# A change to a kernel

A Trainium2 kernel in raw Bass. Each change is traced through the code before it is run; then its result is given, and at the end why.

## The inputs

From the reference program:

~~~python
kernel_name = 'mk_conv_attn_hybrid_d2_conv_nhwc256_r2_33e697'
~~~

The reference program's inputs, by name, type and shape:

~~~text
x: float32 [4, 32, 32, 128]
L0_conv_W_up: float32 [512, 128]
L0_conv_conv_w: float32 [256, 1, 4]
L0_conv_conv_b: float32 [256]
L0_conv_Wq: float32 [64, 4, 4]
L0_conv_Wk: float32 [64, 4, 4]
L0_conv_Wv: float32 [64, 4, 4]
L0_conv_W_i: float32 [8, 768]
L0_conv_b_i: float32 [8]
L0_conv_W_f: float32 [8, 768]
L0_conv_b_f: float32 [8]
L0_conv_norm_w: float32 [256]
L0_conv_skip: float32 [256]
L0_conv_W_down: float32 [128, 256]
L1_attn_fc_w: float32 [128, 128]
L1_attn_fc_b: float32 [128]
L1_attn_score_w: float32 [128]
L1_ffn_Wr: float32 [128, 8]
L1_ffn_br: float32 [8]
L1_ffn_ln_g: float32 [8, 128]
L1_ffn_ln_b: float32 [8, 128]
L1_ffn_W1: float32 [8, 128, 512]
L1_ffn_b1: float32 [8, 512]
L1_ffn_W2: float32 [8, 512, 128]
L1_ffn_b2: float32 [8, 128]
~~~

## The kernel

This version passes the check below. Parts that the changes do not touch are left out, as marked.

~~~python
from contextlib import ExitStack
import concourse.bass as bass
from concourse import mybir
ALU = mybir.AluOpType
ACT = mybir.ActivationFunctionType
AX = mybir.AxisListType
F32 = mybir.dt.float32
BF16 = mybir.dt.bfloat16
I32 = mybir.dt.int32
U32 = mybir.dt.uint32
P = 128
B = 4
C = 128
S = 1024
T = S // P
N = B * P
TOK = B * S
INNER = 256
HALVES = INNER // P
NH = 8
DH = INNER // NH
HPH = NH // HALVES
DE = DH + 1
BH = B * NH
# ... lines 25 to 43 left out
def bc(ap, axis, n):
    shape = list(ap.shape)
    shape.insert(axis, n)
    return ap.unsqueeze(axis).broadcast_to(shape)
class Ring:
# ... lines 49 to 51 left out
    ORDER = ([(n, "next") for n in NEXT_X]
             + [(n, "late") for n in ("y0", "y1", "down0", "down1", "hnT", "fc", "score")]
             + [("z0", "now"), ("z1", "now")] + [(n, "next") for n in NEXT_K]
             + [("tT", "late"), ("logit", "late")] + [(n, "next") for n in NEXT_U] + [("count", "late")])
# ... lines 56 to 61 stand in the diff
        self.base["end"] = self.base["last"] + len(self.names["last"])
        assert prologue % 2 == 0 and len(self.names["first"]) % 2 == 0 and self.per % 2 == 0
    def pick(self, *stages):
        return [n for n, stage in self.ORDER if stage in stages]
    def use(self, t, name):
        kind = {0: "first", T - 1: "last", T: "end"}.get(t, "middle") if isinstance(t, int) else "middle"
        n = self.base[kind] + self.names[kind].index(name)
        return n % 2, (n // 2 + (t - 1) * (self.per // 2) if kind == "middle" else n // 2)
def block_kernel(nc, a, out):
    ctx = ExitStack()
    with ctx:
# ... lines 73 to 77 left out
        def sem(name):
            if name not in sems:
                sems[name] = ctx.enter_context(nc.semaphore(name))
            return sems[name]
        xs = nc.dram_tensor("expert_rows", [E * REGION + ROWS, XW], F32).ap()
        y2 = nc.dram_tensor("expert_out", [2 * TOK, C], F32).ap()
# ... lines 84 to 90 left out
        before = sb("before", [P, P], BF16)
        ones_b = sb("ones_b", [P, P], BF16)
        headmask = sb("headmask", [P, HPH, DE])
        pick = sb("pick", [96, NH, B], BF16)
        neghead = sb("neghead", [96, NH], BF16)
# ... lines 96 to 103 left out
        hsum = sb("hsum", [96, NH], BF16)
# ... lines 105 to 111 left out
        wgT = sb("wgT", [P, 6, 2 * NH])
        kg = sb("kg", [P, HALVES, P + 2 * NH])
        mg = sb("mg", [P, HALVES, 2 * NH])
# ... lines 115 to 129 left out
        x_tok = sb("x_tok", [P, B, T, C])
        xT = sb("xT", [C, B, S])
# ... lines 132 to 142 left out
        qT = sb("qT", [P, HALVES, B, P])
        qpT = sb("qpT", [P, HALVES, B, P])
        kT = sb("kT", [P, HALVES, B, P])
        ktok = sb("ktok", [P, B, INNER])
        vext = sb("vext", [P, B, NH, DE])
        vs = sb("vs", [P, B, NH, DE])
        gates = sb("gates", [P, 2, B, NH])
# ... lines 150 to 163 left out
        gtok = sb("gtok", [P, 2, B, NH])
# ... lines 165 to 167 left out
        KV = sb("KV", [P, HALVES * B, HPH * DE])
        KVm = sb("KVm", [P, HALVES * B, HPH * DE])
# ... lines 170 to 176 left out
        hn = sb("hn", [P, B, NH, DH])
# ... lines 178 to 229 left out
        def over(buf, lo, *shape):
            flat = buf[:] if len(buf.shape) == 2 else buf[:].rearrange(
                {3: "p a b -> p (a b)", 4: "p a b c -> p (a b c)", 5: "p a b c d -> p (a b c d)"}[len(buf.shape)])
            n = 1
            for d in shape[1:]:
                n *= d
            v = flat[0:shape[0], lo:lo + n]
            if len(shape) == 3:
                return v.rearrange("p (a b) -> p a b", a=shape[1])
            if len(shape) == 4:
                return v.rearrange("p (a b c) -> p a b c", a=shape[1], b=shape[2])
            return v
        wup_n = over(hn, 0, P, 4, C)
        wdn_n = over(hn, 4 * C, C, INNER)
        fcw_n = over(hn, 4 * C + INNER, C, C)
        bdT = over(dd, 0, P, 3, HALVES, P)
        wg_n = over(dsq, 0, 2 * NH, 3 * INNER)
        lngb_n = over(dsq, 3 * INNER, 2 * E, C)
        b1n = over(xrow, 0, E, F)
        bparts = over(xrow.bitcast(BF16), 2 * F, E, 3, C)
        past = over(qT, 0, 1, MOE_TILES, E)
        ina = over(kT, 0, 1, MOE_TILES, E)
        rowt = over(cacc, 0, 1, MOE_TILES, E)
        xin = [over(vs, 0, P, 4, SUBS, XW), over(vext, 0, P, 4, SUBS, XW)]
        hidT = [over(sz, 0, P, FK, ROWS), over(sx, 0, P, FK, ROWS)]
        yout = over(yT, 0, P, OUTS, SUBS, C)
# ... lines 256 to 263 stand in the diff
        pO = [pb(f"pO{i}", [P, 512]) for i in range(2)]
        PRO = ([f"x{i}" for i in range(8)] + ["wup", "wdn", "fcw", "bd0", "bd1", "gate", "lnT"]
               + ["gmean", "gvar", "geffx", "geffm"] + ["b1"]
               + Ring.NEXT_X + Ring.NEXT_K + Ring.NEXT_U)
        ring = Ring(len(PRO))
        def use(t, name):
            if t is None:
                n = PRO.index(name)
                return n % 2, n // 2
            return ring.use(t, name)
        def claim(eng, t, name):
            bank, n = use(t, name)
            if not (isinstance(n, int) and n == 0):
                eng.wait_ge(sem(f"general{bank}_read"), n)
            return pG[bank], sem(f"general{bank}_written")
        def arrived(eng, t, name):
            bank, n = use(t, name)
            eng.wait_ge(sem(f"general{bank}_written"), n + 1)
            return pG[bank], sem(f"general{bank}_read")
# ... lines 283 to 285 left out
        def wait_apart(eng, semaphore, value):
            eng.wait_ge(semaphore, value)
            if not isinstance(value, int):
# ... lines 289 to 298 left out
        def _(sp):
            for b in range(B):
                for h in range(2):
                    sp.dma_start(x_tok[:, b, 4 * h:4 * h + 4, :],
                                 x_d[b, 512 * h:512 * h + 512, :].rearrange("(t p) c -> p t c", p=P)
                                 ).then_inc(sem(f"x_loaded{b}{h}"), 16)
            with nc.allow_non_contiguous_dma(reason="small weights, once"):
# ... lines 306 to 318 left out
                ] + [(bif[NH * b:NH * b + NH, k:k + 1], g(("L0_conv_b_i", "L0_conv_b_f")[k], "(h a) -> h a", a=1))
                     for b in range(B) for k in range(2)]:
                    sp.dma_start(dst, src).then_inc(sem("vectors_loaded"), 16)
            sp.dma_start(w1[:, :, :], a["L1_ffn_W1"].rearrange("e d f -> d e f")).then_inc(sem("w1_loaded"), 16)
            for e in range(E):
                sp.dma_start(w2[:, e, :, :], a["L1_ffn_W2"][e].rearrange("(k p) d -> p k d", p=P)
                             ).then_inc(sem("w2_loaded"), 16)
            sp.wait_ge(sem("bparts_made"), 1)
            for k in range(3):
                sp.dma_start(b2p[k:k + 1, :, :], bparts[:, k:k + 1, :]).then_inc(sem("b2p_made"), 16)
            sp.wait_ge(sem("tails_known"), 1)
            sp.wait_ge(sem("pool_tables_made"), 1)
            for e in range(E):
                row = sp.value_load(tailrow[0:1, e:e + 1], min_val=0, max_val=E * REGION - ROWS)
                sp.dma_start(xs[bass.ds(row, ROWS), :].rearrange("(j p) c -> p j c", p=P), bc(tail[:, :], 1, SUBS)
                             ).then_inc(sem("tails_written"), 16)
            sp.dma_start(xs[E * REGION:E * REGION + ROWS, :].rearrange("(j p) c -> p j c", p=P),
                         bc(tail[:, :], 1, SUBS)).then_inc(sem("tails_written"), 16)
            sp.wait_ge(sem("tails_written"), 16 * (E + 1))
            for k in range(2):
                for b in range(B):
                    sp.wait_ge(sem(f"scattered{k}{b}"), 16 * T)
            sp.wait_ge(sem("table_made"), 1)
            def load(i, u):
                row = sp.value_load(firstrow[0:1, bass.ds(i, 1)], min_val=0, max_val=E * REGION)
                sp.dma_start(xin[u // 4][:, u % 4], xs[bass.ds(row, ROWS), :].rearrange("(j p) c -> p j c", p=P)
# ... lines 345 to 347 left out
            with sp.Fori(1, ROUNDS) as r:
                for u in range(UNROLL):
                    sp.wait_ge(sem(f"y_sent{u}"), 16 * SUBS * r)
                    load(r * UNROLL + u, u)
# ... lines 352 to 361 stand in the diff
                for dst, src in [
                    (wup_n[:, :, :], g("L0_conv_W_up", "(o p) c -> p o c", p=P)),
                    (wdn_n[:, :], g("L0_conv_W_down")),
                    (fcw_n[:, :], g("L1_attn_fc_w")),
# ... lines 366 to 368 left out
                    (wg_n[0:NH, :], g("L0_conv_W_i")),
                    (wg_n[NH:2 * NH, :], g("L0_conv_W_f")),
                ]:
                    act.dma_start(dst, src).then_inc(sem("matrices_loaded"), 16)
            for i in range(8):
                bank, read = arrived(act, None, f"x{i}")
                nc.scalar.activation(xT[:, i // 2, 512 * (i % 2):512 * (i % 2) + 512], bank[:, :],
                                     ACT.Copy).then_inc(read, 1)
            bank, read = arrived(act, None, "wup")
            nc.scalar.activation(wupT[:, :, :].rearrange("p o c -> p (o c)"), bank[:, :], ACT.Copy).then_inc(read, 1)
            bank, read = arrived(act, None, "wdn")
            nc.scalar.activation(wdnT[:, :, :].rearrange("p o c -> p (o c)"), bank[:, 0:256],
                                 ACT.Copy).then_inc(read, 1)
            bank, read = arrived(act, None, "fcw")
# ... lines 383 to 392 left out
            def xm_copy(t, src):
                for f in range(HALVES):
                    bank, read = arrived(act, src, f"xm{f}")
# ... lines 396 to 398 left out
            def qkv(t, src):
                for b in range(B):
                    bank, read = arrived(act, src, f"k{b}")
                    if b == 0 and not (isinstance(t, int) and t == 0):
                        act.wait_ge(sem("state_summed"), t)
                    nc.scalar.activation(ktok[:, b, :].rearrange("p (f c) -> p f c", f=2),
# ... lines 405 to 409 left out
                    bank, read = arrived(act, src, f"v{b}")
                    nc.scalar.activation(vext[:, b, :, 0:DH], bank[:, 0:INNER].rearrange("p (h d) -> p h d", h=NH),
                                         ACT.Copy).then_inc(read, 1)
            def qkv2(t, src):
                bank, read = arrived(act, src, "gateT")
# ... lines 415 to 424 left out
                for n, (name, dst) in enumerate([("q0", qT[:, 0]), ("q1", qT[:, 1]), ("kT0", kT[:, 0]), ("kT1", kT[:, 1])]):
                    bank, read = arrived(act, src, name)
                    nc.scalar.activation(dst.rearrange("p b i -> p (b i)"), bank[:, :], ACT.Copy,
                                         scale=DH ** -0.5 if n < 2 else 1.0).then_inc(read, 1)
            def qkv3(t, src):
# ... lines 430 to 437 left out
                bank, read = arrived(act, src, "gtok")
                if not (isinstance(t, int) and t == 0):
                    act.wait_ge(sem("norm_taken"), 2 * t)
                nc.scalar.activation(gtok[:, 0].rearrange("p b h -> p (b h)"), bank[:, 0:BH],
                                     ACT.Copy).then_inc(sem("gscale_ready"), 1)
                nc.scalar.activation(gtok[:, 1].rearrange("p b h -> p (b h)"), bank[:, BH:2 * BH],
                                     ACT.Copy).then_inc(read, 1)
            def exps(t, h):
                act.wait_ge(sem("exponents_ready"), NH * t + h + 1)
                if not (isinstance(t, int) and t == 0 and h < 2):
                    act.wait_ge(sem("weighted"), NH * t + h - 1)
                nc.scalar.activation(D[:, h % 2].rearrange("p b i -> p (b i)"), pA[h % 2][:, :], ACT.Exp
                                     ).then_inc(sem("decay_ready"), 1)
            def out_copy(t, f):
                act.wait_ge(sem("half_ready"), 2 * t + f + 1)
                if not (isinstance(t, int) and t == 0):
# ... lines 454 to 457 left out
            def attn1(t, s):
                bank, read = arrived(act, t, "hnT")
                nc.scalar.activation(hnmT[:, :, :].rearrange("p b i -> p (b i)"), bank[:, :], ACT.Copy
                                     ).then_inc(read, 1)
            def attn1b(t, s):
                bank, read = arrived(act, t, "fc")
# ... lines 464 to 468 left out
            def attn3(t, s):
                bank, read = arrived(act, t, "tT")
                nc.scalar.activation(xtT[:, :, :].rearrange("p b i -> p (b i)"), bank[:, :], ACT.Copy
                                     ).then_inc(read, 1)
            def attn4(t, s):
                act.wait_ge(sem("pex_ready"), s + 1)
                nc.scalar.activation(pex[:, :, :], pex[:, :, :], ACT.Exp).then_inc(sem("pex_exp"), 1)
# ... lines 476 to 481 left out
            def silu_z(t):
                for f in range(HALVES):
                    bank, read = arrived(act, t, f"z{f}")
                    nc.scalar.activation(sz[:, f].rearrange("p b i -> p (b i)"), bank[:, :], ACT.Silu
                                         ).then_inc(read, 1)
            def step(t):
                first, last = (isinstance(t, int) and t == 0), (isinstance(t, int) and t == T - 1)
# ... lines 489 to 497 left out
                if not first:
                    attn1(t, t - 1)
                exps(t, 6)
                if not first:
# ... lines 502 to 507 left out
                if not first:
# ... lines 509 to 513 left out
                if not first:
# ... lines 515 to 517 left out
                if not first:
                    attn4(t, t - 1)
# ... lines 520 to 524 left out
            attn4(T, T - 1)
            def gelu(r, u):
                i = UNROLL * r + u
                act.wait_ge(sem("weights2_ready"), i + 1)
                if not (isinstance(r, int) and r == 0 and u < 2):
# ... lines 530 to 542 left out
            for t in range(T):
                act.wait_ge(sem("sum_done"), t + 1)
                act.dma_start(out_d[:, t * P:(t + 1) * P, :].rearrange("b p c -> p b c"),
                              x_tok[:, :, t, :]).then_inc(sem("stored"), 16)
            act.wait_ge(sem("stored"), 16 * T)
        @block.tensor
        def _(pe):
            mm, tr = nc.tensor.matmul, nc.tensor.transpose
            pe.wait_ge(sem("ident_made"), 1)
            for i in range(8):
                bank, written = claim(pe, None, f"x{i}")
                pe.wait_ge(sem(f"x_loaded{i // 2}{i % 2}"), 16)
                for j in range(4):
                    last = tr(bank[:, P * j:P * j + P], x_tok[:, i // 2, 4 * (i % 2) + j, :], ident[:, :])
                last.then_inc(written, 1)
            bank, written = claim(pe, None, "wup")
# ... lines 559 to 562 left out
            bank, written = claim(pe, None, "wdn")
# ... lines 564 to 566 left out
            bank, written = claim(pe, None, "fcw")
            tr(bank[:, 0:C], fcw_n[:, :], ident[:, :]).then_inc(written, 1)
            pe.wait_ge(sem("bdT_made"), 6)
            for f in range(HALVES):
                bank, written = claim(pe, None, f"bd{f}")
# ... lines 572 to 574 left out
            bank, written = claim(pe, None, "gate")
# ... lines 576 to 578 left out
            bank, written = claim(pe, None, "lnT")
            pe.wait_ge(sem("vectors_loaded"), 16 * 20)
            tr(bank[:, 0:2 * E], lngb_n[:, :], ident[0:16, 0:16]).then_inc(written, 1)
            bank, written = claim(pe, None, "gmean")
            pe.wait_ge(sem("gstats_done"), B)
            mm(bank[:, 0:B], avg4[:, :], gmv[:, :, 0], start=True, stop=True).then_inc(written, 1)
            bank, written = claim(pe, None, "gvar")
            pe.wait_ge(sem("gvar_in"), 1)
            mm(bank[:, 0:B], avg4[:, :], gv[:, :], start=True, stop=True).then_inc(written, 1)
            bank, written = claim(pe, None, "geffx")
            taken(pe, None, "gate")
# ... lines 590 to 593 left out
            bank, written = claim(pe, None, "geffm")
# ... lines 595 to 597 left out
            bank, written = claim(pe, None, "b1")
# ... lines 599 to 601 left out
            def up(t, src, lo, names):
                for f in range(HALVES):
                    bank, written = claim(pe, src, names[f])
                    if isinstance(t, int):
                        rhs = xT[:, :, P * t:P * t + P]
                    else:
                        rhs = xT[:, :, bass.ds(t * P, P)]
                    mm(bank[:, :], wupT[:, lo + f, :], rhs, start=True, stop=True).then_inc(written, 1)
            def qkv(t, src):
# ... lines 611 to 613 left out
                for b in range(B):
                    bank, written = claim(pe, src, f"k{b}")
# ... lines 616 to 622 left out
                    bank, written = claim(pe, src, f"v{b}")
# ... lines 624 to 626 left out
            def qkv2(t, src):
                bank, written = claim(pe, src, "gateT")
# ... lines 629 to 631 left out
                for w, names in ((0, ("q0", "q1")), (1, ("kT0", "kT1"))):
                    for f in range(HALVES):
                        bank, written = claim(pe, src, names[f])
                        mm(bank[:, :], bd[:, w, f, :], xact[:, f].rearrange("p b i -> p (b i)"),
                           start=True, stop=True).then_inc(written, 1)
            def qkv3(t, src):
                for f in range(HALVES):
                    bank, written = claim(pe, src, f"uq{f}")
# ... lines 640 to 643 left out
                bank, written = claim(pe, src, "gtok")
# ... lines 645 to 648 left out
            def head(t, h):
                f, q = h // HPH, DH * (h % HPH)
                if not (isinstance(t, int) and t == 0 and h < 2):
                    pe.wait_ge(sem("decay_ready"), NH * t + h - 1)
                A = pA[h % 2]
                mm(A[:, :], parts[:, 0, :], bc(pick[:, h, :], 2, P), start=True, stop=False)
# ... lines 655 to 657 left out
                if not (isinstance(t, int) and t == 0 and h < 2):
                    pe.wait_ge(sem("weighted"), NH * t + h - 1)
                for b in range(B):
                    last = mm(pS[h % 2][:, P * b:P * b + P], kT[q:q + DH, f, b, :], qT[q:q + DH, f, b, :],
                              start=True, stop=True)
                last.then_inc(sem("scores_ready"), 1)
            def from_state(t, f):
                if not (isinstance(t, int) and t == 0 and f == 0):
                    pe.wait_ge(sem("half_copied"), 4 * t + 2 * f)
                for b in range(B):
                    mm(pO[b // 2][:, (b % 2) * HPH * DE:(b % 2 + 1) * HPH * DE], qpT[:, f, b, :],
                       KVm[:, f * B + b, :], start=(b % 2 == 0), stop=False, skip_group_check=True)
            def values(t, h):
                pe.wait_ge(sem("weighted"), NH * t + h + 1)
# ... lines 672 to 677 left out
            def state(t):
                pe.wait_ge(sem("vs_ready"), t + 1)
                for b in range(B):
                    bank = (pA + pS)[b]
                    for f in range(HALVES):
                        last = mm(bank[:, f * HPH * DE:(f + 1) * HPH * DE], ktok[:, b, P * f:P * f + P],
                                  vs[:, b, HPH * f:HPH * f + HPH, :].rearrange("p h d -> p (h d)"),
                                  start=True, stop=True)
                last.then_inc(sem("state_summed"), 1)
            def attn1(t, s):
                bank, written = claim(pe, t, "hnT")
# ... lines 689 to 692 left out
            def attn1b(t, s):
                bank, written = claim(pe, t, "fc")
# ... lines 695 to 697 left out
            def attn2(t, s):
                bank, written = claim(pe, t, "score")
                taken(pe, t, "fc")
# ... lines 701 to 703 left out
            def attn3(t, s):
                bank, written = claim(pe, t, "tT")
# ... lines 706 to 708 left out
                last.then_inc(written, 1)
            def attn3b(t, s):
                bank, written = claim(pe, t, "logit")
                taken(pe, t, "tT")
# ... lines 713 to 720 stand in the diff
                for b in range(B):
                    for b2 in range(b + 1, B):
                        mm(bank[:, E * b2:E * b2 + E], ones_b[:, :], selb[:, b, :], start=False, stop=False,
                           skip_group_check=True)
                    last = mm(bank[:, B * E:B * E + E], ones_b[:, :], selb[:, b, :], start=False, stop=(b == B - 1),
                              skip_group_check=True)
                last.then_inc(written, 1)
            def turn_heads(t, s):
                for f in range(HALVES):
                    bank, written = claim(pe, t, f"y{f}")
                    pe.wait_ge(sem("hn_ready"), 2 * s + f + 1)
                    for b in range(B):
                        last = tr(bank[:, P * b:P * b + P],
                                  hn[:, b, HPH * f:HPH * f + HPH, :].rearrange("p h d -> p (h d)"), ident[:, :])
                    last.then_inc(written, 1)
            def down(t, s):
                for k in range(2):
                    bank, written = claim(pe, t, f"down{k}")
# ... lines 739 to 751 left out
            def begin(t):
                pe.wait_ge(sem("parts_ready"), t + 1)
                if not (isinstance(t, int) and t == 0):
                    pe.wait_ge(sem("state_taken"), HALVES * B * t)
                head(t, 0)
            def step(t):
                first, last = (isinstance(t, int) and t == 0), (isinstance(t, int) and t == T - 1)
                if first:
# ... lines 760 to 764 left out
                pe.wait_ge(sem("state_ready"), t + 1)
# ... lines 766 to 769 left out
                if not first:
# ... lines 771 to 773 left out
                if not first:
# ... lines 775 to 780 left out
                if not first:
# ... lines 782 to 784 left out
                if not first:
                    attn1b(t, t - 1)
                head(t, 7)
                values(t, 6)
                if not first:
# ... lines 790 to 798 stand in the diff
                    attn3(t, t - 1)
                    attn3b(t, t - 1)
                if not last:
# ... lines 802 to 814 stand in the diff
            attn4(T, T - 1)
            def turn_in(r, u):
                pe.wait_ge(sem(f"rows_loaded{u}"), 16 * (r + 1))
                if not (isinstance(r, int) and r == 0 and u < 2):
# ... lines 819 to 822 left out
            def hidden(r, u):
                i = UNROLL * r + u
                pe.wait_ge(sem("inputs_ready"), i + 1)
                if not (isinstance(r, int) and r == 0 and u < 2):
# ... lines 827 to 833 left out
            def result(r, u):
                i = UNROLL * r + u
                pe.wait_ge(sem("gelu_done"), i + 1)
                if not (isinstance(r, int) and r == 0 and u < 2):
# ... lines 838 to 845 left out
            def round_(r, more):
                for u in range(UNROLL):
# ... lines 848 to 854 left out
                    elif not (isinstance(r, int) and r == 0):
# ... lines 856 to 864 left out
        def _(dve):
# ... lines 866 to 874 left out
            chain(v.memset(KV[:, :, :], 0.0))
            chain(v.memset(mhalf[:, :], -0.5))
            chain(v.memset(eones[:, :], 1.0))
            v.memset(KVm[:, :, :], 0.0).then_inc(sem("state_ready"), 1)
            for i in range(8):
                bank, n = use(None, f"x{i}")
                dve.wait_ge(sem(f"general{bank}_read"), n + 1)
                v.bn_stats(gst[:, i // 2, i % 2, :], xT[:, i // 2, 512 * (i % 2):512 * (i % 2) + 512]
# ... lines 883 to 888 left out
            for w in range(3):
                for f in range(HALVES):
                    v.tensor_tensor(bdT[:, w, f, :].rearrange("p (n d) -> p n d", d=4),
                                    block4[:, :].rearrange("p (n d) -> p n d", d=4),
                                    bc(wqkv_n[:, w, f, :], 1, 32), ALU.mult).then_inc(sem("bdT_made"), 1)
            for f in range(HALVES):
                bank, read = arrived(dve, None, f"bd{f}")
                v.tensor_copy(bd[:, :, f, :], bank[:, 0:3 * P].rearrange("p (w c) -> p w c", w=3)).then_inc(read, 1)
            bank, read = arrived(dve, None, "gate")
            v.tensor_copy(wgT[:, :, :].rearrange("p j g -> p (j g)"), bank[:, 0:96]).then_inc(read, 1)
            bank, read = arrived(dve, None, "lnT")
            v.tensor_copy(lngbT[:, :], bank[:, 0:2 * E]).then_inc(read, 1)
            bank, read = arrived(dve, None, "gmean")
# ... lines 902 to 906 left out
            bank, read = arrived(dve, None, "gvar")
            v.tensor_scalar(gr[:, :], bank[:, 0:B], GN_EPS, None, ALU.add).then_inc(read, 1)
            dve.wait_ge(sem("gr_done"), 1)
            for b in range(B):
                v.tensor_scalar(xT[:, b, :], xT[:, b, :], gm[:, b:b + 1], gr[:, b:b + 1], ALU.subtract, ALU.mult
                                ).then_inc(sem("xn_ready"), 1)
            bank, read = arrived(dve, None, "geffx")
            chain(v.tensor_copy(kg[:, 0, P:P + 16], bank[:, 0:16]))
            v.tensor_copy(kg[:, 1, 0:16], bank[:, 16:32]).then_inc(read, 1)
            bank, read = arrived(dve, None, "geffm")
# ... lines 917 to 922 left out
            bank, read = arrived(dve, None, "b1")
# ... lines 924 to 930 left out
            def halo(t, f):
                if isinstance(t, int) and t == 0:
                    v.memset(xm[:, f, :, 0:CONV - 1], 0.0).then_inc(sem("halo_moved"), 1)
                else:
                    dve.wait_ge(sem("conv_done"), 2 * t - 1 + f)
                    v.tensor_copy(xm[:, f, :, 0:CONV - 1], xm[:, f, :, P:P + CONV - 1]).then_inc(sem("halo_moved"), 1)
            def conv(t, src, halves=range(HALVES)):
                for f in halves:
                    dve.wait_ge(sem("tap0_done"), 2 * t + f + 1)
                    for k in range(1, CONV):
                        if k > 1:
                            dve.wait_ge(sem("tap_done"), (2 * t + f) * (CONV - 2) + k - 1)
                        v.scalar_tensor_tensor(cacc[:, f], xm[:, f, :, k:k + P], convw[:, f, k:k + 1], cacc[:, f],
                                               ALU.mult, ALU.add
                                               ).then_inc(sem("tap_done" if k < CONV - 1 else "conv_done"), 1)
            def gate(t, src):
                taken(dve, src, "gateT")
                if isinstance(t, int) and t == 0:
                    v.memset(rcar[:, 0:1], NEG).then_inc(sem("gate_chain"), 1)
                else:
                    v.tensor_copy(rcar[:, 0:1], gc[:, 1, P - 1:P]).then_inc(sem("gate_chain"), 1)
                v.tensor_scalar(fmin[:, :], gpre[:, 1, :], 0.0, None, ALU.min
                                ).then_inc(sem("gate_chain"), 1)
                dve.wait_ge(sem("fln_done"), t + 1)
                dve.wait_ge(sem("gate_chain"), 10 * t + 2)
                v.tensor_tensor_scan(lc[:, :], fmin[:, :], fabs[:, :], lcar[:, 0:1], ALU.add, ALU.subtract
                                     ).then_inc(sem("gate_chain"), 1)
                dve.wait_ge(sem("gate_chain"), 10 * t + 3)
                v.tensor_copy(lcar[:, :], lc[:, P - 1:P]).then_inc(sem("gate_chain"), 1)
                v.tensor_tensor(gc[:, 0, :], gpre[:, 0, :], lc[:, :], ALU.subtract).then_inc(sem("g_done"), 1)
                dve.wait_ge(sem("g_done"), t + 1)
                dve.wait_ge(sem("gate_chain"), 10 * t + 4)
                v.tensor_tensor_scan(gc[:, 1, :], gc[:, 0, :], gc[:, 0, :], rcar[:, 0:1], ALU.max, ALU.max
                                     ).then_inc(sem("c_ready"), 1)
                dve.wait_ge(sem("c_ready"), t + 1)
                v.tensor_scalar(rcar[:, 1:2], gc[:, 1, P - 1:P], -1.0, None, ALU.mult).then_inc(sem("r_end_ready"), 1)
                v.tensor_tensor(fmin[:, :], lc[:, :], gc[:, 1, :], ALU.add).then_inc(sem("m_ready"), 1)
                v.tensor_copy(parts[0:BH], gc[:, :, :]).then_inc(sem("gate_chain"), 1)
                dve.wait_ge(sem("gate_chain"), 10 * t + 5)
                v.tensor_tensor(r1[:, :, :], gc[:, :, :], parts[0:BH], ALU.subtract).then_inc(sem("gate_chain"), 1)
                dve.wait_ge(sem("gate_chain"), 10 * t + 6)
                v.tensor_copy(parts[BH:2 * BH], r1[:, :, :]).then_inc(sem("gate_chain"), 1)
                v.tensor_copy(gmid[:, :, :], r1[:, :, :]).then_inc(sem("gate_chain"), 1)
                dve.wait_ge(sem("gate_chain"), 10 * t + 8)
                v.tensor_tensor(r2[:, :, :], r1[:, :, :], gmid[:, :, :], ALU.subtract).then_inc(sem("gate_chain"), 1)
                dve.wait_ge(sem("gate_chain"), 10 * t + 9)
                v.tensor_copy(parts[2 * BH:3 * BH], r2[:, :, :]).then_inc(sem("gate_chain"), 1)
                dve.wait_ge(sem("gate_chain"), 10 * t + 10)
                v.tensor_tensor(cexp[:, :, :], bc(parts[:, 1, :], 1, B), bc(ofbatch[:, :], 2, P), ALU.mult
                                ).then_inc(sem("parts_ready"), 1)
            def qprime(t, src):
                for f in range(HALVES):
                    bank, read = arrived(dve, src, f"uq{f}")
                    taken(dve, src, f"q{f}")
                    v.tensor_tensor(qpT[:, f].rearrange("p b i -> p (b i)"), qT[:, f].rearrange("p b i -> p (b i)"),
                                    bank[:, :], ALU.mult).then_inc(sem("qp_ready"), 1)
                    v.tensor_copy(decay[:, f, :], bank[:, :].rearrange("p (b i) -> p b i", b=B)[:, :, P - 1]
                                  ).then_inc(read, 1)
            def weigh(t, h):
                dve.wait_ge(sem("decay_ready"), NH * t + h + 1)
                dve.wait_ge(sem("scores_ready"), NH * t + h + 1)
                v.tensor_tensor(PT[:, h % 2].rearrange("p b i -> p (b i)"), pS[h % 2][:, :],
                                D[:, h % 2].rearrange("p b i -> p (b i)"), ALU.mult).then_inc(sem("weighted"), 1)
            def new_state(t):
                dve.wait_ge(sem("state_summed"), t + 1)
                for b in range(B):
                    for f in range(HALVES):
                        v.scalar_tensor_tensor(KV[:, f * B + b, :], KV[:, f * B + b, :], decay[:, f, b:b + 1],
                                               (pA + pS)[b][:, f * HPH * DE:(f + 1) * HPH * DE],
                                               ALU.mult, ALU.add).then_inc(sem("state_taken"), 1)
            def norm_a(t, f):
# ... lines 1002 to 1015 left out
                v.tensor_tensor(dd[:, f].rearrange("p b h d -> p (b h) d"), num.rearrange("p b h d -> p (b h) d"),
                                bc(mu[:, f].rearrange("p b h -> p (b h)"), 2, DH), ALU.subtract
                                ).then_inc(sem("norm_read"), 1)
            def norm_b(t, f):
                dve.wait_ge(sem("dsq_done"), 2 * t + f + 1)
                v.tensor_reduce(var[:, f], dsq[:, f], AX.X, ALU.add).then_inc(sem("norm_chain"), 1)
                dve.wait_ge(sem("norm_chain"), 8 * (2 * t + f) + 6)
                v.tensor_tensor(var[:, f], var[:, f], rr[:, f], ALU.mult).then_inc(sem("norm_chain"), 1)
                dve.wait_ge(sem("norm_chain"), 8 * (2 * t + f) + 7)
                v.tensor_tensor(var[:, f], var[:, f], rr[:, f], ALU.mult).then_inc(sem("norm_chain"), 1)
                dve.wait_ge(sem("norm_chain"), 8 * (2 * t + f) + 8)
                v.tensor_scalar(var[:, f], var[:, f], 1.0 / DH, LN_EPS, ALU.mult, ALU.add).then_inc(sem("var_c"), 1)
            def norm2(t, f):
# ... lines 1029 to 1031 left out
                v.tensor_tensor(hn[:, :, HPH * f:HPH * f + HPH, :], dd[:, f], bc(rr[:, f], 3, DH), ALU.mult
                                ).then_inc(sem("hn_ready"), 1)
            def gated(t, s, f):
                bank, read = arrived(dve, t, f"y{f}")
# ... lines 1036 to 1041 left out
            def row(t, b):
                if isinstance(t, int):
                    return x_tok[:, b, t, :]
                return x_tok[:, b, bass.ds(t, 1), :].rearrange("p a c -> p (a c)")
            def xtok(t, k):
                if isinstance(t, int):
                    return x_tok[:, 2 * k:2 * k + 2, t, :]
                return x_tok[:, 2 * k:2 * k + 2, bass.ds(t, 1), :].rearrange("p b a c -> p b (a c)")
            def residual(t, s):
                for k in range(2):
                    bank, read = arrived(dve, t, f"down{k}")
# ... lines 1053 to 1068 left out
            def attn2(t, s):
                bank, read = arrived(dve, t, "score")
# ... lines 1071 to 1075 left out
                v.tensor_tensor(wat[:, :, :], bc(esc[:, :], 1, B), bc(emax[:, :], 2, B), ALU.subtract
# ... lines 1077 to 1079 left out
            def attn3(t, s):
# ... lines 1081 to 1087 left out
                v.tensor_tensor(wat[:, :, :], wat[:, :, :], bc(wsum[:, :], 2, B), ALU.mult).then_inc(sem("softmax_chain"), 1)
# ... lines 1089 to 1104 left out
            def attn4(t, s):
                dve.wait_ge(sem("rs3_ready"), s + 1)
                for b in range(B):
                    v.tensor_scalar(xt[:, b, :], row(s, b), mv3[:, b, 0:1], rs3[:, b:b + 1], ALU.subtract,
                                    ALU.mult).then_inc(sem("xt_ready"), 1)
                v.tensor_tensor(v2[:, :], rs3[:, :], rs3[:, :], ALU.mult).then_inc(sem("variance_chain"), 1)
                dve.wait_ge(sem("variance_chain"), 2 * s + 1)
                v.tensor_tensor(v2[:, :], v2[:, :], mv3[:, :, 1], ALU.mult).then_inc(sem("variance_chain"), 1)
                dve.wait_ge(sem("variance_chain"), 2 * s + 2)
                v.tensor_scalar(v2[:, :], v2[:, :], LN_EPS, None, ALU.add).then_inc(sem("v2_ready"), 1)
            def attn5(t, s):
                bank, read = arrived(dve, t, "logit")
                v.tensor_tensor(lg[:, :, :], bank[:, 0:B * E].rearrange("p (b e) -> p b e", b=B), bc(brb[:, :], 1, B),
                                ALU.add).then_inc(read, 1)
                taken(dve, t, "logit")
                v.tensor_reduce(lmax[:, :], lg[:, :, :], AX.X, ALU.max).then_inc(sem("rank_chain"), 1)
                other = bc(lg[:, :, :], 2, E)
                own = bc(lg[:, :, :], 3, E)
                v.tensor_tensor(cmp[:, :, :, :], other, own, ALU.is_gt).then_inc(sem("rank_chain"), 1)
                v.tensor_tensor(ceq[:, :, :, :], other, own, ALU.is_equal).then_inc(sem("rank_chain"), 1)
                dve.wait_ge(sem("rank_chain"), 6 * s + 1)
                v.tensor_tensor(pex[:, :, :], lg[:, :, :], bc(lmax[:, :], 2, E), ALU.subtract
                                ).then_inc(sem("pex_ready"), 1)
                dve.wait_ge(sem("rank_chain"), 6 * s + 3)
                v.tensor_tensor(ceq[:, :, :, :].rearrange("p b e f -> p b (e f)"),
                                ceq[:, :, :, :].rearrange("p b e f -> p b (e f)"),
                                bc(lower8[:, :, :].rearrange("p e f -> p (e f)"), 1, B), ALU.mult
                                ).then_inc(sem("rank_chain"), 1)
                dve.wait_ge(sem("rank_chain"), 6 * s + 4)
                v.tensor_tensor(cmp[:, :, :, :], cmp[:, :, :, :], ceq[:, :, :, :], ALU.add).then_inc(sem("rank_chain"), 1)
                dve.wait_ge(sem("rank_chain"), 6 * s + 5)
                v.tensor_reduce(rank[:, :, :], cmp[:, :, :, :], AX.X, ALU.add).then_inc(sem("rank_chain"), 1)
                dve.wait_ge(sem("rank_chain"), 6 * s + 6)
# ... lines 1138 to 1145 stand in the diff
                v.tensor_tensor(offs[:, :], offs[:, :], bank[:, B * E:B * E + E], ALU.add).then_inc(read, 1)
                dve.wait_ge(sem("pex_exp"), s + 1)
                dve.wait_ge(sem("oh_done"), 2 * s + 2)
                v.tensor_tensor(tmpk[:, :, :, :].rearrange("p k b e -> p k (b e)"),
                                oh[:, :, :, :].rearrange("p k b e -> p k (b e)"),
                                bc(pex[:, :, :].rearrange("p b e -> p (b e)"), 1, 2), ALU.mult
# ... lines 1152 to 1158 left out
                if not (isinstance(s, int) and s == 0):
# ... lines 1160 to 1163 left out
                v.tensor_tensor(xrow[:, :, :, C].rearrange("p b k -> p k b"), wk[:, :, :], bc(wks[:, :], 1, 2),
# ... lines 1165 to 1169 left out
                for b in range(B):
                    v.tensor_scalar(xrow[:, b, :, 0:C], bc(xt[:, b, :], 1, 2), rs4[:, b:b + 1], None, ALU.mult
                                    ).then_inc(sem("row_part"), 1)
                v.tensor_tensor(tmpk[:, :, :, :].rearrange("p k b e -> p k (b e)"),
                                oh[:, :, :, :].rearrange("p k b e -> p k (b e)"),
                                bc(pos[:, :, :].rearrange("p b e -> p (b e)"), 1, 2), ALU.mult
# ... lines 1176 to 1181 left out
            for f in range(HALVES):
                halo(0, f)
            conv(0, None)
            for f in range(HALVES):
                halo(1, f)
            gate(0, None)
            qprime(0, None)
            dve.wait_ge(sem("b2p_made"), 48)
            chain(v.tensor_copy(offs[:, :], region0[:, :]))
            def step(t):
                first, last = (isinstance(t, int) and t == 0), (isinstance(t, int) and t == T - 1)
                weigh(t, 0)
                if not first:
                    norm2(t - 1, 0)
                    norm2(t - 1, 1)
                weigh(t, 1)
                weigh(t, 2)
                if not first:
# ... lines 1200 to 1214 stand in the diff
                weigh(t, 6)
                norm_a(t, 0)
                weigh(t, 7)
# ... lines 1218 to 1234 stand in the diff
            between(dve, step)
            for f in range(HALVES):
                norm2(T - 1, f)
            for f in range(HALVES):
# ... lines 1239 to 1244 stand in the diff
            attn5(T, T - 1)
            attn6(T, T - 1)
            taken(dve, T, "count")
            chain(v.tensor_copy(tailrow[:, :], offs[0:1, :]))
# ... lines 1249 to 1255 left out
            tile_i = bc(til[:, :], 2, E)
            chain(v.tensor_tensor(past[:, :, :], bc(tend[:, :], 1, MOE_TILES), tile_i, ALU.is_le))
# ... lines 1258 to 1260 left out
            chain(v.tensor_tensor(ina[:, :, :], bc(tbeg[:, :], 1, MOE_TILES), tile_i, ALU.is_le))
            chain(v.tensor_tensor(ina[:, :, :], ina[:, :, :], past[:, :, :], ALU.subtract))
            chain(v.tensor_tensor(rowt[:, :, :], tile_i, bc(tbeg[:, :], 1, MOE_TILES), ALU.subtract))
            chain(v.tensor_scalar(rowt[:, :, :], rowt[:, :, :], float(ROWS), None, ALU.mult))
            chain(v.tensor_tensor(rowt[:, :, :], rowt[:, :, :], bc(region0[0:1, :], 1, MOE_TILES), ALU.add))
# ... lines 1266 to 1282 left out
            def y_out(r, u):
                i = UNROLL * r + u
                dve.wait_ge(sem("result_ready"), i + 1)
                if not (isinstance(r, int) and r == 0 and u < OUTS):
# ... lines 1287 to 1291 left out
            def round_(r, more):
                packed = dve.value_load(ahead[0:1, bass.ds(r, 1)], min_val=0, max_val=E ** UNROLL - 1)
                for u in range(UNROLL):
# ... lines 1295 to 1301 left out
                    elif not (isinstance(r, int) and r == 0):
# ... lines 1303 to 1305 left out
            chain(v.tensor_tensor(digits[:, :, :], shifted, bc(power[:, :], 1, ROUNDS), ALU.mult))
# ... lines 1307 to 1312 left out
                inputs(0, u, dve.value_load(texi[0:1, u:u + 1], min_val=0, max_val=E - 1))
            round_(0, True)
            with dve.Fori(1, ROUNDS - 1) as r:
                round_(r, True)
# ... lines 1317 to 1327 stand in the diff
            g = nc.gpsimd
            made = [0]
            def chain(ins):
                made[0] += 1
# ... lines 1332 to 1348 left out
            chain(g.memset(headmask[:, :, :], 1.0))
            hm = headmask[:, :, :]
# ... lines 1351 to 1353 left out
            for k in range(3):
                chain(select(pick[BH * k:BH * k + BH, :, :], [[1, NH], [NH, B]], ALU.not_equal, 1.0, 0, -1))
            chain(g.memset(spread[:, :, :, :, :], 0.0))
            for f in range(HALVES):
                chain(select(spread[:, f], [[NH, B], [1, HPH], [0, DH]], ALU.not_equal, 1.0, HPH * f, -1))
# ... lines 1359 to 1363 left out
            for h in range(2, NH):
# ... lines 1365 to 1383 left out
            def values_scaled(t):
                w = gtok[:, 0].rearrange("p b h -> p (b h)")
                g.tensor_tensor(vs[:, :, :, :].rearrange("p b h d -> p (b h) d"),
                                vext[:, :, :, :].rearrange("p b h d -> p (b h) d"), bc(w, 2, DE), ALU.mult
                                ).then_inc(sem("vs_ready"), 1)
# ... lines 1389 to 1392 left out
            def rsqrt(ap, n, ready, count, done):
                pool.wait_ge(sem(ready), count)
                g.tensor_tensor(ap, ap, mhalf[:, 0:n], ALU.pow).then_inc(sem(done), 1)
            def scatter(s):
                wait_apart(pool, sem("slots_ready"), s + 1)
                wait_apart(pool, sem("row_part"), (2 + B) * (s + 1))
                for k in range(2):
                    for b in range(B):
                        g.indirect_dma_start(
                            xs, bass.IndirectOffsetOnAxis(slot[:, k, b:b + 1].bitcast(U32), 0), xrow[:, b, k, :], None
                        ).then_inc(sem(f"scattered{k}{b}"), 16)
            def late(s):
                rsqrt(rs3[:, :], B, "var3_ready", s + 1, "rs3_ready")
            def late2(s):
                pool.wait_ge(sem("v2_ready"), s + 1)
                g.tensor_tensor(rs4[:, :], v2[:, :], mhalf[:, 0:B], ALU.pow).then_inc(sem("rs4_ready"), 1)
            def head_rstd(t, f):
                rsqrt(var[:, f].rearrange("p b h -> p (b h)"), B * HPH, "var_c", 2 * t + f + 1, "rstd_ready")
# ... lines 1411 to 1419 stand in the diff
                for f in range(HALVES):
                    g.tensor_scalar(sx[:, f], xact[:, f], vecs[:, 2, f:f + 1], 0.0, ALU.mult, ALU.add
                                    ).then_inc(sem("sx_ready" if f else "sx_half"), 1)
                if not first:
# ... lines 1424 to 1436 stand in the diff
                    scatter(t - 1)
# ... lines 1438 to 1443 stand in the diff
                wait_apart(pool, sem("y_weighted"), UNROLL * r + u + 1)
                for j in range(SUBS):
                    g.indirect_dma_start(
                        y2, bass.IndirectOffsetOnAxis(xin[u // 4][:, u % 4, j, C + 1:C + 2].bitcast(U32), 0),
# ... lines 1448 to 1473 left out
~~~

## The check

Each version is built for the chip and then run in the instruction-level simulator with its race detector on. The run must end, and the outputs must be finite and agree with the reference within bounds. A version can fail by a data race, a semaphore race, a deadlock, NaN or inf, wrong values, a read of memory that it has not written, or a refusal by the build. The simulator fills memory that was never written with NaN and refuses most reads of bytes that still belong to an earlier tile.

## Change 1, to the kernel above

~~~diff
--- before.py
+++ after.py
@@ -56,6 +56,8 @@
     def __init__(self, prologue):
         self.names = {"first": self.pick("now", "next"), "middle": self.pick("now", "next", "late"),
                       "last": self.pick("now", "late"), "end": self.pick("late")}
+        self.names["last"].remove("count")
+        self.names["end"].insert(self.names["end"].index("fc") + 1, "count_before")
         self.per = len(self.names["middle"])
         self.base = {"first": prologue, "middle": prologue + len(self.names["first"])}
         self.base["last"] = self.base["middle"] + (T - 2) * self.per
@@ -256,8 +258,9 @@
         xeT = over(osb, 0, C, WBUFS, ROWS)
         w1f = [over(buf, F * i, C, F) for buf in (D, xact) for i in range(2)]
         w2f = [over(buf, F * i, P, FK * C) for buf in (PT, qpT) for i in range(2)]
-        ya = over(xT, 0, P, 4, 2 * B * C)
-        ya = ya.rearrange("p i (g c) -> p i g c", c=C)
+        ya = [over(xT, 2 * B * C * i, P, 2 * B * C) for i in range(4)]
+        ya += [over(buf, 0, P, 2 * B * C) for buf in (kT, qT, hn, ktok)]
+        ya = [buf.rearrange("p (g c) -> p g c", c=C) for buf in ya]
         pG = [pb(f"pG{i}", [P, 512]) for i in range(2)]
         pA = [pb(f"pA{i}", [P, 512]) for i in range(2)]
         pS = [pb(f"pS{i}", [P, 512]) for i in range(2)]
@@ -352,10 +355,8 @@
             for u in range(UNROLL):
                 sp.wait_ge(sem(f"y_sent{u}"), 16 * SUBS * ROUNDS)
             for t in range(T):
-                if t >= 4:
-                    sp.wait_ge(sem("sum_done"), t - 3)
-                sp.dma_start(ya[:, t % 4], y2.rearrange("(kb t p) c -> t p kb c", kb=2 * B, p=P)[t]
-                             ).then_inc(sem(f"y_loaded{t % 4}"), 16)
+                sp.dma_start(ya[t], y2.rearrange("(kb t p) c -> t p kb c", kb=2 * B, p=P)[t]
+                             ).then_inc(sem(f"y_loaded{t}"), 16)
         @block.scalar
         def _(act):
             with nc.allow_non_contiguous_dma(reason="small weights, once"):
@@ -713,8 +714,8 @@
                 for b in range(B):
                     last = mm(bank[:, E * b:E * b + E], xtT[:, b, :], wr[:, :], start=True, stop=True)
                 last.then_inc(written, 1)
-            def attn4(t, s):
-                bank, written = claim(pe, t, "count")
+            def attn4(t, s, name="count"):
+                bank, written = claim(pe, t, name)
                 pe.wait_ge(sem("sel_ready"), s + 1)
                 mm(bank[:, 0:B * E], before[:, :], selb[:, :, :].rearrange("p b e -> p (b e)"), start=True,
                    stop=False, skip_group_check=True)
@@ -790,9 +791,9 @@
                     attn2(t, t - 1)
                 up(t, t, 2, ("z0", "z1"))
                 values(t, 7)
-                pe.wait_ge(sem("decay_ready"), NH * t + NH)
-                state(t)
                 if not last:
+                    pe.wait_ge(sem("decay_ready"), NH * t + NH)
+                    state(t)
                     qkv(t + 1, t)
                     qkv2(t + 1, t)
                 if not first:
@@ -802,13 +803,14 @@
                     qkv3(t + 1, t)
                 if not last:
                     begin(t + 1)
-                if not first:
+                if not first and not last:
                     attn4(t, t - 1)
             between(pe, step)
             turn_heads(T, T - 1)
             down(T, T - 1)
             attn1(T, T - 1)
             attn1b(T, T - 1)
+            attn4(T, T - 2, "count_before")
             attn2(T, T - 1)
             attn3(T, T - 1)
             attn3b(T, T - 1)
@@ -1138,8 +1140,8 @@
                 for k in range(2):
                     v.tensor_scalar(oh[:, k], rank[:, :, :], float(k), None, ALU.is_equal).then_inc(sem("oh_done"), 1)
                 v.tensor_scalar(selb[:, :, :], rank[:, :, :], 1.5, None, ALU.is_lt).then_inc(sem("sel_ready"), 1)
-            def attn6(t, s):
-                bank, read = arrived(dve, t, "count")
+            def attn6(t, s, name="count"):
+                bank, read = arrived(dve, t, name)
                 v.tensor_tensor(pos[:, :, :], bank[:, 0:B * E].rearrange("p (b e) -> p b e", b=B),
                                 bc(offs[:, :], 1, B), ALU.add).then_inc(sem("route_chain"), 1)
                 dve.wait_ge(sem("route_chain"), 7 * s + 1)
@@ -1200,15 +1202,15 @@
                     gated(t, t - 1, 0)
                     gated(t, t - 1, 1)
                 weigh(t, 3)
+                if not last:
+                    conv(t + 1, t, [0])
+                    halo(t + 2, 0)
                 if not first:
                     residual(t, t - 1)
                 weigh(t, 4)
                 weigh(t, 5)
                 if not first:
                     attn1(t, t - 1)
-                if not last:
-                    conv(t + 1, t, [0])
-                    halo(t + 2, 0)
                 if not last:
                     conv(t + 1, t, [1])
                     halo(t + 2, 1)
@@ -1218,17 +1220,21 @@
                 if not first:
                     attn2(t, t - 1)
                 norm_b(t, 0)
-                new_state(t)
+                if not last:
+                    new_state(t)
                 norm_a(t, 1)
                 if not first:
                     attn3(t, t - 1)
+                if last:
+                    norm_b(t, 1)
                     attn4(t, t - 1)
-                if not last:
-                    gate(t + 1, t)
+                    return
+                if not first:
+                    attn4(t, t - 1)
+                gate(t + 1, t)
                 if not first:
                     attn5(t, t - 1)
-                if not last:
-                    qprime(t + 1, t)
+                qprime(t + 1, t)
                 norm_b(t, 1)
                 if not first:
                     attn6(t, t - 1)
@@ -1239,6 +1245,8 @@
                 gated(T, T - 1, f)
             residual(T, T - 1)
             attn1(T, T - 1)
+            attn5(T, T - 2)
+            attn6(T, T - 2, "count_before")
             attn2(T, T - 1)
             attn3(T, T - 1)
             attn4(T, T - 1)
@@ -1317,11 +1325,11 @@
             round_(ROUNDS - 1, False)
             y_out(ROUNDS - 1, UNROLL - 1)
             for t in range(T):
-                dve.wait_ge(sem(f"y_loaded{t % 4}"), 16 * (t // 4 + 1))
-                v.tensor_tensor(x_tok[:, :, t, :], x_tok[:, :, t, :], ya[:, t % 4, 0:B], ALU.add
+                dve.wait_ge(sem(f"y_loaded{t}"), 16)
+                v.tensor_tensor(x_tok[:, :, t, :], x_tok[:, :, t, :], ya[t][:, 0:B], ALU.add
                                 ).then_inc(sem("sum_a"), 1)
                 dve.wait_ge(sem("sum_a"), t + 1)
-                v.tensor_tensor(x_tok[:, :, t, :], x_tok[:, :, t, :], ya[:, t % 4, B:2 * B], ALU.add
+                v.tensor_tensor(x_tok[:, :, t, :], x_tok[:, :, t, :], ya[t][:, B:2 * B], ALU.add
                                 ).then_inc(sem("sum_done"), 1)
         @block.gpsimd
         def _(pool):
@@ -1411,9 +1419,10 @@
             def row_rstd(s):
                 rsqrt(rs1[:, :], B, "var1_ready", s + 1, "rs1_ready")
             def step(t):
-                first = isinstance(t, int) and t == 0
-                pool.wait_ge(sem("gscale_ready"), t + 1)
-                values_scaled(t)
+                first, last = (isinstance(t, int) and t == 0), (isinstance(t, int) and t == T - 1)
+                if not last:
+                    pool.wait_ge(sem("gscale_ready"), t + 1)
+                    values_scaled(t)
                 wait_apart(pool, sem("xact_ready"), 2 * t + 2)
                 if not first:
                     wait_apart(pool, sem("y_ready"), 2 * t)
@@ -1424,13 +1433,19 @@
                     row_rstd(t - 1)
                 square(t, 0)
                 head_rstd(t, 0)
-                pool.wait_ge(sem("state_taken"), B * HALVES * (t + 1))
-                g.tensor_tensor(KVm[:, :, :], KV[:, :, :],
-                                bc(headmask[:, :, :].rearrange("p h d -> p (h d)"), 1, HALVES * B),
-                                ALU.mult).then_inc(sem("state_ready"), 1)
+                if not last:
+                    pool.wait_ge(sem("state_taken"), B * HALVES * (t + 1))
+                    g.tensor_tensor(KVm[:, :, :], KV[:, :, :],
+                                    bc(headmask[:, :, :].rearrange("p h d -> p (h d)"), 1, HALVES * B),
+                                    ALU.mult).then_inc(sem("state_ready"), 1)
                 square(t, 1)
                 if not first:
                     late(t - 1)
+                if last:
+                    head_rstd(t, 1)
+                    late2(t - 1)
+                    return
+                if not first:
                     late2(t - 1)
                 head_rstd(t, 1)
                 if not first:
@@ -1438,6 +1453,7 @@
             between(pool, step)
             row_rstd(T - 1)
             late(T - 1)
+            scatter(T - 2)
             late2(T - 1)
             scatter(T - 1)
             def send(r, u):
~~~

### Trace

1. Hunks in diff order.
- Ring: "last" loses `count`; "end" gains `count_before` after `fc`. Touches the banks and counts of pG0/pG1.
- `ya`: one strided view becomes eight buffers (four in xT, then kT, qT, hn, ktok).
- sp tail: the `sum_done` waits go; `y_loaded{t}` is one semaphore per t.
- PE `attn4`: takes a bank name.
- PE step: `state(t)` and its `decay_ready` wait only when not last; `attn4` skipped when last; the tail adds `attn4(T, T - 2, "count_before")`.
- DVE `attn6`: takes a name.
- DVE step: `conv(t + 1, t, [0])` and `halo(t + 2, 0)` move before `residual`.
- DVE step: when last, `new_state` is skipped, `norm_b(t, 1)` and `attn4` run, then return; `attn5` and `attn6` are skipped.
- DVE tail: adds `attn5(T, T - 2)` and `attn6(T, T - 2, "count_before")`.
- DVE final sum: uses `ya[t]` and waits for 16.
- Pool step: `values_scaled` and the KVm update are skipped when last; early return without `scatter`; the tail adds `scatter(T - 2)`.

2. Ring contents, T = 8. The late names are y0, y1, down0, down1, hnT, fc, score, tT, logit, count. After the change "last" is y0 y1 down0 down1 hnT fc score z0 z1 tT logit, 11 names. "end" is y0 y1 down0 down1 hnT fc count_before score tT logit count, 11 names. PE claim order in step 7 (turn_heads, down, attn1, attn1b, attn2, `up` for z, attn3, attn3b) fits the first list. The PE tail (turn_heads, down, attn1, attn1b, attn4 with count_before, attn2, attn3, attn3b, attn4) fits the second. "end" now starts at an odd distance from "last". `use` computes `n % 2` and `n // 2` from the absolute index, so the odd base alone does no harm.

3. Counts. Let L = base["last"]. The assert makes prologue, first and per even, so L is even; put m = L/2. Bank 0 holds L, L+2, ..., L+10; logit of step 7 is L+10, bank 0, n = m+5. For "end": y0 is L+11, bank 1, n = m+5; y1 is L+12, bank 0, n = m+6; down0 is L+13, bank 1; down1 is L+14, bank 0; logit is L+20, bank 0, n = m+10.

4. Who reads logit of step 7? It is written by PE `attn3b(7, 6)`, still called in the step. Its reader is `attn5`: `bank, read = arrived(dve, t, "logit")`, whose add does `.then_inc(read, 1)`. Before the change DVE ran `attn5(7, 6)` in step 7. Now the DVE step returns after `attn4(t, t - 1)`, and the only call for s = 6 is `attn5(T, T - 2)`, t = 8. There `use(8, "logit")` is kind "end", index L+20. No DVE call names L+10 any more. ACT and Pool show no call that reads logit.

5. Does PE need that read? In the tail, `turn_heads(T, T - 1)` claims y0: bank 1 needs m+5 reads, which y1, down1, fc, z0 and tT of step 7 complete. It then claims y1 with `eng.wait_ge(sem(f"general{bank}_read"), n)`, n = m+6 on bank 0. The bank 0 entries before it are the m of earlier periods plus y0, down0, hnT, score, z1 and logit: m+6 entries, one read each. With logit unread the count stops at m+5. PE halts at the claim of y1.

6. Can DVE free it later? After the step DVE runs norm2 twice, then `gated(T, T - 1, 0)` and `gated(T, T - 1, 1)`. The latter opens with `arrived(dve, t, "y1")`, which waits general0_written >= m+7. PE has written only m+6 on bank 0. DVE waits on PE and PE waits on a read that no instruction supplies, so the wait is endless on every schedule.

7. Would a later DVE position help? Even past y1, `attn5(8, 6)` waits for general0_written >= m+11, which comes from PE `attn3b(8, 7)`. That follows PE `attn4(T, T - 2, "count_before")`, which waits `sel_ready` >= 7. The seventh `sel_ready` comes from this same `attn5`, s = 6. This is a second closed cycle, independent of the first.

8. ACT is unchanged and calls `attn4(t, t - 1)` in step 7, waiting `pex_ready` >= 7, produced only by `attn5` with s = 6. ACT therefore also parks in step 7. Whether something DVE needs in step 7 follows it (lines 520 to 524) is left out; if so, the stop merely comes earlier.

9. Could something fail before step 7? The moved conv: `conv(t+1, t, [0])` waits `tap0_done` >= 2(t+1)+1, and `halo(t+2, 0)` waits `conv_done` >= 2t+3, which is the increment of conv half 0 for t+1. For t = 0: tap0 3, conv_done 3. For t = 6: 15 and 15; halo(8, 0) still runs as before. Half 1 follows with `tap_done` counts (2(t+1)+1)*2 + k-1, still in issue order. The taps of cacc each wait on their predecessor. The ACT ordering of tap 0 is left out, so its relation to `residual` cannot be closed here.

10. Norm and Pool in step 7: `norm_b(7, 1)` waits norm_chain 8*15+6, after `norm_a(7, 1)`. Pool does square(7, 1), late(6), head_rstd(7, 1), late2(6); DVE does norm_b(7, 1), then attn4, which waits `rs3_ready` >= 7 from late(6). `var_c` 16 precedes `v2_ready` 7, matching Pool's new order. No cycle here.

11. Last-step state: with `new_state(7)` skipped, Pool's `state_taken` wait and KVm write are skipped too. `begin(8)` is not called, and `state_ready` needs only 8 (the initial one plus seven updates). Balanced.

12. `ya` shapes: each part is 2*4*128 = 1024 elements. xT holds 4096 per partition, exactly four parts; kT and qT hold 2*4*128 = 1024, hn 4*8*32 = 1024, ktok 4*256 = 1024. All fit, and `over` handles three- and four-dimensional buffers. This gives no build refusal, and these loads come long after the stop.

13. Weighing: the missing read of logit L+10 is certain and is met at the first "end" claim on bank 0. The `sel_ready`/logit cycle would stop the kernel even without it. Nothing printed suggests an earlier race or refusal. The forecast is a hang: PE at the y1 claim in `turn_heads(T, T - 1)`, DVE at y1 in `gated`, ACT on `pex_ready`.

Verdict before the run: it deadlocks (chance of passing: 3 in 100).

### Result

The version deadlocked.

~~~text
DeadlockException: Deadlock detected!
simulate(): machine quiescent with 13 timeline(s) still parked — deadlock:
  Core 0: DVE waits for PE, PE waits for DVE.
  The program has branches, so an instruction said to be still to come may never run.
  Core 0: DVE is stuck at I-3541 (EventSemaphore, just before kernel.py:1040): general0_written (Sem150) is 125 and must be >= 126. PE I-2090 (Matmult, kernel.py:734) would add 1, but comes 4 instructions after I-2086, where PE is stuck; 4 more instructions would add to it.
  Core 0: PE is stuck at I-2086 (EventSemaphore, just before kernel.py:734): general0_read (Sem151) is 124 and must be >= 125. DVE I-3542 (TensorScalarPtr, kernel.
~~~

## Trying a fix

Steps 4 to 6 found this: DVE needs general0_written 126 (it has 125) for `y1`, PE needs general0_read 125 (it has 124). A repair must read step 7's `logit` under its own index, before `gated`; between `norm2` and `gated`, the ring and PE stay unchanged.

~~~diff
--- before.py
+++ after.py
@@ -1242,9 +1242,9 @@
             for f in range(HALVES):
                 norm2(T - 1, f)
+            attn5(T - 1, T - 2)
             for f in range(HALVES):
                 gated(T, T - 1, f)
             residual(T, T - 1)
             attn1(T, T - 1)
-            attn5(T, T - 2)
             attn6(T, T - 2, "count_before")
             attn2(T, T - 1)
~~~

`attn5(T - 1, T - 2)` waits for the already written 125 and supplies read 125, so PE can claim `y1`. It also raises `pex_ready` and `sel_ready` to 7, which frees ACT and lets `count_before` run. The remaining risk is a later fault that the stop hid, in the deferred `attn6` and `scatter` or in the new `ya` buffers; the printed waits order these, so passing is likely. Chance of passing: 86 in 100.

The patched version passed the check.

The run confirms the cause: with `attn5(T - 1, T - 2)` ahead of `gated`, the check passes; the patched version was not run on a chip. It cures the fault and keeps the rest of the change. It gives up part of the deferral, since `attn5` for s = 6 now precedes `gated`, `residual` and `attn1`. The "must" of the try is too strict about the place: the read need only come before `gated(T, T - 1, 1)`, the call that waits for `y1`, and the message shows that DVE had already passed `gated(T, T - 1, 0)`. No run tested the other hunks alone. The forecast's "the printed waits order these" rests partly on left-out lines.

## Why change 1 failed

The rule comes from the code: `claim` waits until all n earlier uses of the bank are read. Before the change, `attn5(t, t - 1)` in step 7 gave the read of `logit` that the tail's first claim on bank 0, which was then the claim of `y0`, waits for.

A chip would hang too. The waits are ordinary semaphore waits, and the increments that would satisfy each of them stand behind the other engine's wait; the Trainium skill's page on debugging hangs lists unsatisfiable waits as a cause.

The trace in hindsight. The forecast was right, and steps 4 to 6 decided it.

The second cycle of step 7 (`sel_ready` 7 against the "end" logit) has the same misnamed, late call behind it, so it is not a separate fault. The patched version does not have it, since `attn5(T - 1, T - 2)` supplies `sel_ready` before PE's added `attn4`. The same call supplies `pex_ready` 7 from step 8.

Steps 2 and 5 rested partly on left-out lines for claim order and for one read per entry; the message's counts agree. Step 9's open point about tap 0 is settled for the simulator by the patched version's pass.

To carry over. When a consumer is moved out of a step while its producer stays, check that it still names the same ring entry (here the `t` given to `arrived`) and that its read comes before the producer's next claim on that bank is needed.
